# A change to a kernel

A Trainium2 kernel in raw Bass. Each change is traced through the code before it is run; then its result is given, and at the end why.

## The inputs

From the reference program:

~~~python
kernel_name = 'mk_conv_preact_d2_conv_nhwc768_r2_3e757d'
~~~

The reference program's inputs, by name, type and shape:

~~~text
x: float32 [4, 32, 32, 384]
L0_conv_in_proj_w: float32 [384, 384]
L0_conv_conv_w: float32 [192, 1, 3, 3]
L0_conv_conv_b: float32 [192]
L0_conv_x_proj_w: float32 [4, 56, 192]
L0_conv_dt_projs_w: float32 [4, 192, 24]
L0_conv_dt_projs_b: float32 [4, 192]
L0_conv_A_logs: float32 [768, 16]
L0_conv_Ds: float32 [768]
L0_conv_out_norm_g: float32 [192]
L0_conv_out_norm_b: float32 [192]
L0_conv_out_proj_w: float32 [384, 192]
L1_conv_router_w: float32 [4, 384]
L1_conv_router_b: float32 [4]
L1_conv_fc1_w: float32 [4, 96, 384]
L1_conv_fc1_b: float32 [4, 96]
L1_conv_fc2_w: float32 [4, 384, 96]
L1_conv_fc2_b: float32 [4, 384]
~~~

## The kernel

This version passes the check below. Parts that the changes do not touch are left out, as marked.

~~~python
from contextlib import ExitStack
import concourse.bass as bass
from concourse import mybir
F32 = mybir.dt.float32
BF16 = mybir.dt.bfloat16
ALU = mybir.AluOpType
ACT = mybir.ActivationFunctionType
AX_X = mybir.AxisListType.X
P = 128
BATCH = 4
HW = 32
L = HW * HW
# ... lines 13 to 15 left out
DI = 192
HALF = DI - P
# ... lines 18 to 37 left out
BLK = 8
# ... lines 39 to 43 left out
CARRIES = {(2, 11): 0, (2, 12): 1, (2, 14): 2, (2, 15): 3, (3, 8): 4, (3, 11): 5}
ROUND_AT = (7, 10, 13)
ROUNDS = 3
AHEAD = 2
LN2 = 0.693147
LOG_MAX = 80.0
Y_STORED = 16 * 3
LAST_U = UNITS - 1
KINDS = (2, 0, 1)
XD = ((0, 2, 1, 3), (0, 1, 2, 3))
def need(eng, semaphore, value):
    if isinstance(value, int) and value <= 0:
        return
    eng.wait_ge(semaphore, value)
def neighbours(chunk):
    assert C // GN_GROUPS <= P
    return [c for c in range(NC) if abs(c - chunk) <= 1]
def halves():
    return [slice(q * BANK, (q + 1) * BANK) for q in range(L // BANK)]
def unit_of(u):
    return u // 4, u // 2 % 2, u % 2
def chunks_of(u):
    order = [("Z", ch) for ch in range(4)] + [("BT", 0)]
    if u % 2 == 0:
        order += [("UT", ch) for ch in range(4)]
    return order + [("DUP", i) for i in range(2 * CG)]
CHUNK = {}
for _u in range(UNITS):
    for _what in chunks_of(_u):
        CHUNK[(_u, *_what)] = len(CHUNK)
def chunk_slot(what, i):
    return {"Z": (0, 1, 2, 3), "BT": (4,), "UT": (5, 7, 10, 13), "DUP": (15, 16, 17, 18, 19, 20)}[what][i]
def u_load(b, what):
    return 3 * b + ("flat", "turned", "skip").index(what)
def by_block(t):
    return t.rearrange("p (j k) -> p k j", k=BLK)
def turned_from(t):
    return t.rearrange("p (j k w) -> p k w j", k=BLK, w=HW)
def turned_to(t):
    return t.rearrange("p (k w j) -> p k w j", k=BLK, w=HW)
def load_rows(sp, d, keep, shared, u):
    b, o, s = unit_of(u)
    rows = keep["rows"]
    sp.dma_start(rows[0:R], d["xd"][b, o, s * PR:s * PR + R]).then_inc(shared["rows_in"], 16)
    sp.dma_start(rows[PR:PR + N], d["xd"][b, o, 2 * PR + s * N:2 * PR + (s + 1) * N]).then_inc(shared["rows_in"], 16)
def load_u(sp, d, keep, shared, b, what):
    part = slice(b % 2 * HALF, (b % 2 + 1) * HALF)
    src = d["u"][b // 2] if what == "skip" else d["ub"][b // 2, ("flat", "turned").index(what)]
    sp.dma_start(keep["u01"][:], src[b % 2]).then_inc(shared["u_in"], 16)
    for lh in range(2):
        dst, rest = keep["u2"][lh * HALF:(lh + 1) * HALF], src[2, part]
        if what == "skip":
            sp.dma_start(dst, rest[:, halves()[lh]]).then_inc(shared["u_in"], 16)
        else:
            sp.dma_start(dst.rearrange("c (k j) -> c k j", k=BLK),
                         rest.rearrange("c (k r j) -> c k r j", k=BLK, r=2)[:, :, lh]).then_inc(shared["u_in"], 16)
def round_cols(r):
    return slice(r * BANK, (r + 1) * BANK)
def tokens(t, blk):
    return t[:, blk * P:(blk + 1) * P]
class Units:
    def __init__(self, nc, ctx, keep, ys, shared):
        def sb(name, shape, dt=F32):
            return ctx.enter_context(nc.sbuf_tensor("m_" + name, shape, dt))
        def sem(name):
            return ctx.enter_context(nc.semaphore("m_" + name))
        self.nc, self.keep, self.shared = nc, keep, shared
        flat = {k: ys[k][:].rearrange("p a l -> p (a l)") for k in ("y0", "y1")}
        self.zs, self.ez = flat["y0"][:, 0:ROUNDS * BANK], flat["y0"][:, ROUNDS * BANK:]
        self.dt_of = self.zs.rearrange("p (k c) -> p k c", k=BLK)
        self.lnz = flat["y1"][:, 0:ROUNDS * BANK]
        self.dup = (ys["y1"], sb("dup", [P, CG, L]))
        self.wz = flat["y1"][:, ROUNDS * BANK:]
        self.ut = sb("ut", [P, BLK, DI])
        self.dtut = sb("dtut", [P, 2, BLK, DI])
        self.bt = sb("bt", [P, 2, N, BLK])
        self.amin = sb("amin", [P, UNITS // BATCH * STEPS])
        self.aneg = sb("aneg", [P, UNITS // BATCH * STEPS])
        self.dsum = sb("dsum", [P, 2])
        self.dd = keep["area"][:].rearrange("p a l -> p (a l)").rearrange("p (n k j) -> p n k j", n=N, k=BLK)
# ... lines 124 to 129 stand in the diff
        self.dsum_ready = sem("dsum_ready")
        self.abs_ready = sem("abs_ready")
        self.exp_ready = sem("exp_ready")
        self.w_ready = sem("w_ready")
        self.ln_ready = sem("ln_ready")
        self.short_ready = sem("short_ready")
        self.log_ready = sem("log_ready")
        self.floor_ready = sem("floor_ready")
        self.dt_ready = sem("dt_ready")
        self.dtu_ready = sem("dtu_ready")
        self.d_even = sem("d_even")
        self.d_odd = sem("d_odd")
        self.b_row = sem("b_row")
    def build_d(self, eng, tt, u, piece):
        eng.wait_ge(self.chunk_taken, CHUNK[u, "BT", 0] + 1)
        need(eng, self.b_row, STEPS * (u - 1) + 6 * (piece + 1) if u else 0)
        rows_n = slice(4 * piece, 4 * piece + 4)
        shape = [P, 4 * BLK, HALF]
        tt(self.dd[:, rows_n].rearrange("p n k j -> p (n k) j"),
           self.bt[:, u % 2, rows_n].rearrange("p n k -> p (n k)").unsqueeze(2).broadcast_to(shape),
           self.keep["mask"][:].unsqueeze(1).broadcast_to(shape), ALU.mult).then_inc(self.d_odd if piece % 2 else self.d_even, 1)
    def chunk(self, pe, u, what, i):
        b, o, s = unit_of(u)
        pm, rows, u01, u2, eye = self.pm, self.keep["rows"], self.keep["u01"], self.keep["u2"], self.keep["eye"]
        need(pe, self.chunk_taken, CHUNK[u, what, i])
        if what == "Z":
            pe.wait_ge(self.shared["rows_in"], 16 * 2 * (u + 1))
            for x in range(2):
                mm = pe.matmul(pm[:, x * DI:(x + 1) * DI], tokens(rows[0:R + 1], 2 * i + x), self.keep["wdt"][:, o + 2 * s],
                               start=True, stop=True)
        if what == "BT":
            for blk in range(BLK):
                mm = pe.transpose(pm[:, blk * N:(blk + 1) * N], tokens(rows[PR:PR + N], blk), eye[PR:PR + N, PR:PR + N])
        if what == "UT":
# ... lines 164 to 184 stand in the diff
        act.wait_ge(self.chunk_done, CHUNK[u, what, i] + 1)
        if what == "Z":
            need(act, self.dtu_ready, u)
            need(act, self.dt_ready, ROUNDS * u)
            dst, src = self.zs[:, 2 * DI * i:2 * DI * (i + 1)], pm[:, 0:2 * DI]
        if what == "BT":
            need(act, self.d_even, 2 * (u - 1))
            need(act, self.d_odd, 2 * (u - 1))
            dst = self.bt[:, u % 2].rearrange("p n k -> p k n")
            src = pm[:, 0:BLK * N].rearrange("p (k n) -> p k n", k=BLK)
        if what == "UT":
            need(act, self.dtu_ready, u)
            dst, src = self.ut[:, 2 * i:2 * i + 2], pm[:, 0:2 * DI].rearrange("p (x c) -> p x c", x=2)
        if what == "DUP":
            dst, src = self.dup[u % 2][:, i // 2, halves()[i % 2]], pm[:]
        if what == "Z" and u:
            nc.scalar.copy(dst, src)
            nc.scalar.activation(self.ez[:, 2 * DI * i:2 * DI * (i + 1)], src, ACT.Abs).then_inc(self.chunk_taken, 1)
        else:
            nc.scalar.copy(dst, src).then_inc(self.chunk_taken, 1)
    def exponent(self, act, u, part):
        nc, zs, ez = self.nc, self.zs, self.ez
        if part == 0:
            act.wait_ge(self.chunk_taken, CHUNK[u, "Z", 3] + 1)
            nc.scalar.activation(ez, zs, ACT.Abs).then_inc(self.abs_ready, 1)
        if part == 1:
            if u:
                act.wait_ge(self.chunk_taken, CHUNK[u, "Z", 3] + 1)
            else:
                act.wait_ge(self.abs_ready, 1)
            nc.scalar.activation(ez, ez, ACT.Exp, scale=-1.0).then_inc(self.exp_ready, 1)
        if part == 2:
            act.wait_ge(self.exp_ready, u + 1)
            nc.scalar.activation(self.wz, ez, ACT.Identity, bias=1.0).then_inc(self.w_ready, 1)
    def build_rows(self, act, u, piece, lo, hi):
        if lo == 0:
            act.wait_ge(self.chunk_taken, CHUNK[u, "BT", 0] + 1)
            need(act, self.b_row, STEPS * (u - 1) + 6 * (piece + 1) if u else 0)
        for at in range(lo, min(hi, 4 * BLK)):
            n, blk = 4 * piece + at // BLK, at % BLK
            row = self.nc.scalar.activation(self.dd[:, n, blk], self.keep["mask"][:], ACT.Identity,
                                            scale=self.bt[:, u % 2, n, blk:blk + 1])
        if hi >= 4 * BLK:
            row.then_inc(self.d_even, 1)
    def times_u(self, dve, u):
        dve.wait_ge(self.dt_ready, ROUNDS * (u + 1))
        dve.wait_ge(self.chunk_taken, CHUNK[u - u % 2, "UT", 3] + 1)
        need(dve, self.b_row, STEPS * (u - 1))
        self.nc.vector.tensor_tensor(self.dtut[:, u % 2].rearrange("p k c -> p (k c)"), self.zs, self.ut[:].rearrange("p k c -> p (k c)"),
                                     ALU.mult).then_inc(self.dtu_ready, 1)
class Norm:
    def __init__(self, nc, ctx, keep, ys):
        def sb(name, shape):
            return ctx.enter_context(nc.sbuf_tensor("n_" + name, shape, F32))
        def sem(name):
            return ctx.enter_context(nc.semaphore("n_" + name))
        self.nc, self.keep, self.ys = nc, keep, ys
        self.yt, self.sz = (ys[k][:].rearrange("p a l -> p (a l)").rearrange("p (t b c) -> p t b c", b=2, c=DI) for k in ("y1", "y0"))
        self.rest = keep["u01"][:].rearrange("p (t c) -> p t c", c=P)
        self.st = sb("st", [P, TT, 2, 6])
        self.mv = sb("mv", [P, TT, 2, 2])
        self.scale = sb("scale", [P, TT, 2])
        self.shift = sb("shift", [P, TT, 2])
        self.eps = sb("eps", [P, 1])
        self.y_in, self.sz_in = sem("y_in"), sem("sz_in")
        self.yt_done = sem("yt_done")
        self.yt_taken = sem("yt_taken")
        self.eps_ready = sem("eps_ready")
        self.stat_ready = sem("stat_ready")
        self.std_ready = sem("std_ready")
        self.shift_ready = sem("shift_ready")
        self.normal = sem("normal")
        self.gate_ready = sem("gate_ready")
        self.chain = sem("chain")
        self.links = 0
    def link(self, dve, ins):
        self.links += 1
        ins.then_inc(self.chain, 1)
        dve.wait_ge(self.chain, self.links)
    def turn(self, pe, ps, t):
        for kind in range(KIND):
            mm = pe.transpose(ps[:, kind * P:(kind + 1) * P], self.ys["y0"][:, kind, t * P:(t + 1) * P], self.keep["eye"][:])
        mm.then_inc(self.yt_done, 1)
    def take(self, act, ps, pair, t):
        act.wait_ge(self.yt_done, pair * TT + t + 1)
        self.nc.scalar.copy(self.yt[:, t, :, 0:P], ps[:, 0:2 * P].rearrange("p (b c) -> p b c", b=2))
        return self.nc.scalar.copy(self.yt[:, t, :, P:DI], ps[:, 2 * P:3 * P].rearrange("p (b c) -> p b c", b=2))
# ... lines 272 to 296 left out
    def gate(self, dve, pair, half):
        ts = slice(half * TT // 2, (half + 1) * TT // 2)
        whole = self.yt[:, ts].rearrange("p t b c -> p (t b) c")
        shape = [P, TT, DI]
# ... lines 301 to 305 left out
        tt(self.rest[:, ts].rearrange("p t (b c) -> p t b c", b=2), self.yt[:, ts, :, P:DI], self.sz[:, ts, :, P:DI], ALU.mult)
# ... lines 307 to 309 left out
def head(nc, d, keep, keep_from, ys, m, shared):
    with ExitStack() as ctx:
        def sb(name, shape, dt=F32):
            return ctx.enter_context(nc.sbuf_tensor("h_" + name, shape, dt))
        def sem(name):
            return ctx.enter_context(nc.semaphore("h_" + name))
        eye, gavg = keep["eye"], keep["gavg"]
# ... lines 317 to 327 left out
        zt = sb("zt", [P, TT, 2 * DI])
# ... lines 329 to 340 left out
        weights_in = {name: sem(f"{name}_in") for name in ("eye", "gavg", "win", "conv_p", "wx")}
# ... lines 342 to 379 left out
        def _(sp):
# ... lines 381 to 397 left out
            weights(eye=eye)
# ... lines 399 to 441 left out
        def _(pe):
            pe.wait_ge(weights_in["eye"], 16)
# ... lines 444 to 448 left out
            def transposes(b):
                pe.wait_ge(x_in[b], 16)
                for c in range(NC):
                    buf = big_for("T", b, c)
                    for t in range(TT):
                        mm = pe.transpose(buf[:, t * P:(t + 1) * P], xin[b % 2][:, t, c * P:(c + 1) * P], eye[:])
# ... lines 455 to 474 left out
            def in_proj_x(pair, kinds):
                pe.wait_ge(xn_ready, 2 * (pair + 1))
                pe.wait_ge(weights_in["win"], 16)
                for kind in kinds:
                    buf = big_for("X", pair, kind)
                    for q in halves():
# ... lines 481 to 483 left out
                        else:
                            for b in range(2):
                                for c in range(NC):
                                    mm = pe.matmul(buf[b * HALF:(b + 1) * HALF, q], win[:, c, P:DI], xn[b][:, c, q],
                                                   start=(c == 0), stop=(c == NC - 1))
                    mm.then_inc(xh_done, 1)
            def in_proj_z(pair, tiles):
                for t in tiles:
                    i = pair * TT + t
                    need(pe, z_ready, i - 1)
                    for b in range(2):
                        for c in range(NC):
                            mm = pe.matmul(pz[i % 2][:, b * DI:(b + 1) * DI], xn[b][:, c, t * P:(t + 1) * P], win[:, c, DI:C],
                                           start=(c == 0), stop=(c == NC - 1))
                    mm.then_inc(z_done, 1)
            def x_proj(pair, ats):
                pe.wait_ge(weights_in["wx"], 16)
                bufs = [big_for("P", pair, at) for at in ats]
                for q in halves():
# ... lines 503 to 506 left out
                    for at, buf in zip(ats, bufs):
                        o, b = XD[pair][at] // 2, XD[pair][at] % 2
                        rest_rows = slice(b * HALF, (b + 1) * HALF)
# ... lines 510 to 557 left out
        def _(act):
# ... lines 559 to 575 left out
            def silu_z(pair, tiles):
                for t in tiles:
# ... lines 578 to 580 left out
                    nc.scalar.activation(zt[:, t], pz[i % 2][:, 0:2 * DI], ACT.Silu).then_inc(z_ready, 1)
            def silu_conv(pair, kind):
# ... lines 583 to 590 left out
                nc.scalar.activation(xb[0].rearrange("p (k j) -> p k j", k=BLK), by_block(acc[:, kind]),
# ... lines 592 to 594 left out
            def take_xd(pair, at):
# ... lines 596 to 603 left out
                else:
                    nc.scalar.copy(dst[0:3 * PR].rearrange("p (k j) -> p k j", k=BLK), by_block(src[0:3 * PR]))
# ... lines 606 to 634 left out
            for part in range(3):
                m.exponent(act, 0, part)
# ... lines 637 to 666 left out
            m.build_rows(act, 0, 2, 0, 2 * BLK)
# ... lines 668 to 754 left out
def scan(nc, d, keep, ys, m, norm, shared):
    with ExitStack() as ctx:
        def sb(name, shape, dt=F32):
            return ctx.enter_context(nc.sbuf_tensor("s_" + name, shape, dt))
        def sem(name):
            return ctx.enter_context(nc.semaphore("s_" + name))
        eye, u01, u2 = (keep[k] for k in ("eye", "u01", "u2"))
        m.wz = sb("wz", [P, ROUNDS * BANK])[:]
        zs, ez, wz, pm, dd, dtut = m.zs, m.ez, m.wz, m.pm, m.dd, m.dtut
# ... lines 764 to 769 left out
        py = ctx.enter_context(nc.psum_tensor("s_py", [P, L], F32))
# ... lines 771 to 786 left out
        def flow(s):
            return slice(None, None, -1) if s else slice(None)
# ... lines 789 to 791 left out
        def _(sp):
            def load_crow(n):
# ... lines 794 to 796 left out
                for par in range(2):
                    row = d["xd"][b, o, 3 * PR + s * N + 2 * (n % NP) + par]
                    sp.dma_start(crow[par * HALF:(par + 1) * HALF, n % CROWS], row.partition_broadcast(HALF))\
                      .then_inc(crow_in[n % CROWS], 16)
            def store_y(b):
                sp.wait_ge(y_taken, 2 * (taken(b, 1) + 1))
                part = slice(b % 2 * HALF, (b % 2 + 1) * HALF)
                sp.dma_start(d["y"][b // 2, b % 2], y01[:]).then_inc(y_stored[b // 2], 16)
                rows = d["y"][b // 2, 2, part].rearrange("c (h x w) -> x c h w", x=2, w=HW // 2)
                for x in range(2):
                    sp.dma_start(rows[x], y2[x * HALF:(x + 1) * HALF].rearrange("c (h w) -> c h w", w=HW // 2))\
# ... lines 808 to 837 left out
        def _(pe):
            def spread_b(u, i):
# ... lines 840 to 847 left out
                for blk in range(BLK):
                    for r in range(2):
                        here = slice(r * HALF, (r + 1) * HALF)
                        for par in range(2):
                            mm = pe.matmul(pb[par * HALF:(par + 1) * HALF, step % 2, r * BANK + blk:(r + 1) * BANK:BLK],
                                           dtut[here, u % 2, blk, g * HALF:(g + 1) * HALF], dd[here, 2 * n + par, blk],
                                           start=True, stop=True)
                mm.then_inc(b_row, 1)
            def carry(b, piece, made):
                pe.wait_ge(y_added, made)
                if piece < 4:
                    q, w = halves()[piece // 2], piece % 2
                    mm = pe.matmul(py[:, q].rearrange("p (w h) -> p w h", h=HW)[:, w * HW // 4:(w + 1) * HW // 4], eye[:],
                                   y01[:].rearrange("p (h w) -> p w h", w=HW)[:, piece * HW // 4:(piece + 1) * HW // 4],
                                   start=False, stop=False)
                else:
                    for x in range(2):
                        lh = x ^ (piece - 4)
                        here, cols = slice(lh * HALF, (lh + 1) * HALF), slice(x * HW // 2, (x + 1) * HW // 2)
                        mm = pe.matmul(py2[x * HALF:(x + 1) * HALF].rearrange("p (w h) -> p w h", h=HW)[:, :, lh * HW // 2:(lh + 1) * HW // 2],
                                       eye[here, here], y2[here].rearrange("p (h w) -> p w h", w=HW)[:, cols], start=False, stop=False)
                mm.then_inc(y_carried, 1)
                pe.wait_ge(y_carried, len(CARRIES) * b + piece + 1)
            def add_y(n, part):
                b, o, s = unit_of(n // NP)
                first, last = n % (2 * NP) == 0, n % (2 * NP) == 2 * NP - 1
                if first and part == 0:
                    need(pe, y_taken, 2 * taken(b, o))
                at = n % TRIPLES * CG
                pe.wait_ge(hc_ready, 2 * n + (1 if part == 0 else 2))
                need(pe, y_added, CG * n + part)
                for r in range(2):
                    here = slice(r * HALF, (r + 1) * HALF)
                    into = (part + r) % CG
                    opens, closes = first and part == (0, 0, 1)[into], last and part == (2, 1, 2)[into]
                    for x in range(2):
                        if into < 2:
                            dst, src = py[x * HALF:(x + 1) * HALF, halves()[into]], h[here, at + x, halves()[into]]
                        else:
                            dst, src = py2[x * HALF:(x + 1) * HALF], h[here, at + 2, halves()[x]]
                        mm = pe.matmul(dst, eye[here, here], src, start=opens, stop=closes)
# ... lines 889 to 892 left out
            for u in range(UNITS):
                for i in range(STEPS):
# ... lines 895 to 905 left out
                    elif 6 <= i < 6 + TT:
# ... lines 907 to 911 left out
                        norm.turn(pe, pm, t)
# ... lines 913 to 915 left out
        def _(act):
            def logarithm(u, r):
# ... lines 918 to 920 left out
                nc.scalar.activation(pm[:], ez[:, round_cols(r)], ACT.Ln, bias=1.0).then_inc(ln_ready, 1)
            def share(k):
                return 4 * BLK * k // 12
# ... lines 924 to 940 left out
            for u in range(UNITS):
                b, o, s = unit_of(u)
                for i in range(STEPS):
# ... lines 944 to 962 left out
                    if u == LAST_U and 6 <= i < 6 + TT:
                        norm.take(act, pm, 0, i - 6).then_inc(norm.yt_taken, 1)
# ... lines 965 to 968 left out
        def _(dve):
            def softplus(u, r, part):
                at = round_cols(r)
                count = ROUNDS * u + r + 1
                if part == 0:
                    dve.wait_ge(w_ready, u + 1)
                    dve.wait_ge(ln_ready, count)
                    nc.vector.scalar_tensor_tensor(pm[:], wz[:, at], -1.0, pm[:], ALU.add, ALU.subtract).then_inc(short_ready, 1)
                if part == 1:
                    dve.wait_ge(short_ready, count)
                    nc.vector.tensor_tensor(pm[:], ez[:, at], pm[:], ALU.subtract).then_inc(log_ready, 1)
                if part == 2:
                    dve.wait_ge(log_ready, count)
                    nc.vector.scalar_tensor_tensor(pm[:], ez[:, at], LN2, pm[:], ALU.mult, ALU.max).then_inc(floor_ready, 1)
                if part == 3:
                    dve.wait_ge(floor_ready, count)
                    nc.vector.scalar_tensor_tensor(zs[:, at], zs[:, at], 0.0, pm[:], ALU.max, ALU.add).then_inc(dt_ready, 1)
            def take_y(b):
# ... lines 987 to 990 left out
                nc.vector.scalar_tensor_tensor(y01[:], u01[:], dsum[:, 0:1], py[:], ALU.mult, ALU.add).then_inc(y_taken, 1)
                nc.vector.scalar_tensor_tensor(y2[:], u2[:], dsum[:, 1:2], py2[:], ALU.mult, ALU.add).then_inc(y_taken, 1)
# ... lines 993 to 1026 left out
        def _(pool):
            def times_c(n, groups):
# ... lines 1029 to 1031 left out
                here = h[:, at + groups.start:at + groups.stop]
                nc.gpsimd.tensor_tensor(here, here, c.unsqueeze(1).broadcast_to([P, groups.stop - groups.start, L]),
# ... lines 1034 to 1042 left out
def tail(nc, d, keep, ys, norm, shared):
    with ExitStack() as ctx:
        def sb(name, shape, dt=F32):
            return ctx.enter_context(nc.sbuf_tensor("t_" + name, shape, dt))
        def sem(name):
            return ctx.enter_context(nc.semaphore("t_" + name))
        eye, gavg, wout, gam, bet, wr, rb, b1, b2, spread, eyeb = (
            keep[k] for k in ("eye", "gavg", "wout", "gam", "bet", "wr", "rb", "b1", "b2", "spread", "eyeb"))
# ... lines 1051 to 1140 left out
        sums = [s for s in order if s[0] in ("STA", "STB", "LG")]
# ... lines 1142 to 1144 left out
        def together(b):
            return slice(b, BATCH) if b >= 2 else slice(b, b + 1)
# ... lines 1147 to 1158 left out
        def _(sp):
            def load_xt(b, dst, chunks):
                sp.dma_start(dst, d["xt"][b, chunks].rearrange("c p l -> p c l")).then_inc(xt_in[b], 16)
            load_xt(0, area[:, 0:NC], slice(0, NC))
            load_xt(1, area[:, NC:2 * NC], slice(0, NC))
            load_xt(3, area[:, 2 * NC:BLK], slice(0, 2))
            load_xt(3, xt3[:].unsqueeze(1), slice(2, NC))
# ... lines 1166 to 1171 left out
            load_xt(2, area[:, 0:NC], slice(0, NC))
# ... lines 1173 to 1182 left out
        def _(pe):
# ... lines 1184 to 1186 left out
            def gated_back(pair, kind, half):
                pe.wait_ge(norm.gate_ready, 2 * pair + half + 1)
                for t in range(half * TT // 2, (half + 1) * TT // 2):
                    mm = pe.transpose(big_of("BK", pair, kind)[:, t * P:(t + 1) * P], norm.gated(t, kind), eye[:])
# ... lines 1191 to 1194 left out
            def project_rest(b, c, q):
                r = slice(b % 2 * HALF, (b % 2 + 1) * HALF)
# ... lines 1197 to 1234 left out
            def logits(b):
                pe.wait_ge(small_taken, little.index(("LR", b)) + 1)
                need(pe, lg_ready, b)
                for j in range(TURN):
                    mm = pe.transpose(stat[:, LOGITS + j * P:LOGITS + (j + 1) * P], lrow[:, j * P:(j + 1) * P], eye[:])
# ... lines 1240 to 1258 left out
            def second_layer(b, t):
# ... lines 1260 to 1263 left out
                tok = slice(t * P, (t + 1) * P)
# ... lines 1265 to 1268 left out
                for c in range(NC):
                    mm = pe.matmul(ps[:, c * P:(c + 1) * P], x1[:, b, c, tok], eye[:], start=False, stop=(c == NC - 1),
# ... lines 1271 to 1478 left out
def kept(nc, ctx, d):
    def sb(name, shape, dt=F32):
        return ctx.enter_context(nc.sbuf_tensor("k_" + name, shape, dt))
    keep = dict(
        eye=sb("eye", [P, P]), eyeb=sb("eyeb", [P, P], BF16), gavg=sb("gavg", [P, NC * NC, P]),
        wout=sb("wout", [P, 2, C]),
        gam=sb("gam", [P, DI]), bet=sb("bet", [P, DI]), wr=sb("wr", [P, NC, PR]), rb=sb("rb", [P, EXPERTS]),
# ... lines 1486 to 1488 left out
    keep["area"] = sb("area", [P, BLK, L])
    keep["rows"] = sb("rows", [2 * PR, L])
    keep["ones"] = keep["rows"][R:R + 1]
    keep["u01"] = sb("u01", [P, L])
    keep["u2"] = sb("u2", [P, BANK])
    keep["wdt"] = sb("wdt", [R + 1, DIRS, DI])
    keep["apar"] = sb("apar", [P, DIRS * STEPS])
    keep["dpar"] = sb("dpar", [P, 2, DIRS])
    keep["mask"] = sb("mask", [P, HALF])
# ... lines 1498 to 1501 left out
def bass_vision_mamba_moe(nc, x, eye, win, wx, gavg, conv_p, ones, wdt, apar, dpar, mask, wout, ln_g, ln_b, wr, rb, w1, b1, w2, b2, spread, eyeb, out):
    def scratch(name, shape, dt=F32):
        return nc.dram_tensor("scratch_" + name, shape, dt, kind="Internal").ap()
    d = dict(
        x=x.rearrange("b h w c -> b (h w) c"), eye=eye, win=win, wx=wx, gavg=gavg, conv_p=conv_p, ones=ones, wdt=wdt,
        apar=apar, dpar=dpar, mask=mask, wout=wout, ln_g=ln_g, ln_b=ln_b, wr=wr, rb=rb, w1=w1, b1=b1, w2=w2, b2=b2, spread=spread, eyeb=eyeb,
        out=out.rearrange("b h w c -> b (h w) c"),
        xt=scratch("xt", (BATCH, NC, P, L)), sz=scratch("sz", (PAIRS, P, TT, 2 * DI)),
# ... lines 1510 to 1513 left out
        def sem(name):
            return ctx.enter_context(nc.semaphore(name))
# ... lines 1516 to 1529 left out
def lay_out(np, a):
# ... lines 1531 to 1533 left out
    o["eye"] = np.eye(P, dtype=f)
# ... lines 1535 to 1541 left out
    for r in range(2):
        w = xw[2 * r:2 * r + 2]
        for at, part in ((r * PR, slice(0, R)), (2 * PR + r * N, slice(R, R + N)), (3 * PR + r * N, slice(R + N, R + 2 * N))):
            cols = slice(at, at + part.stop - part.start)
            wx[:, 0, :, cols] = w[:, 0:P, part]
            wx[:, 1, 0:HALF, cols] = wx[:, 1, HALF:P, cols] = w[:, P:, part]
# ... lines 1548 to 1551 left out
    cp = np.concatenate([by_kind(a["L0_conv_conv_w"].reshape(DI, 9).T), by_kind(a["L0_conv_conv_b"][None])], -1)
    o["conv_p"] = np.ascontiguousarray(cp.transpose(1, 0, 2))
    wdt = np.zeros((R + 1, DIRS, DI), f)
# ... lines 1555 to 1557 left out
    logs = a["L0_conv_A_logs"].reshape(DIRS, CG, HALF, NP, 2)
    o["apar"] = np.ascontiguousarray(logs.transpose(4, 2, 0, 1, 3).reshape(P, DIRS * STEPS))
    skips = a["L0_conv_Ds"].reshape(DIRS, DI)
    o["dpar"] = np.ascontiguousarray(by_kind(skips)[[0, 2]].transpose(1, 0, 2))
    o["mask"] = np.concatenate([np.eye(HALF, dtype=f)] * 2)
# ... lines 1563 to 1578 left out
    o["eyeb"] = o["eye"].astype(np.dtype("bfloat16"))
    return o
_INS = ["x", "eye", "win", "wx", "gavg", "conv_p", "ones", "wdt", "apar", "dpar", "mask", "wout", "ln_g", "ln_b", "wr", "rb", "w1", "b1", "w2",
# ... lines 1582 to 1600 left out
~~~

## The check

Each version is built for the chip and then run in the instruction-level simulator with its race detector on. The run must end, and the outputs must be finite and agree with the reference within bounds. A version can fail by a data race, a semaphore race, a deadlock, NaN or inf, wrong values, a read of memory that it has not written, or a refusal by the build. The simulator fills memory that was never written with NaN and refuses most reads of bytes that still belong to an earlier tile. The race detector takes semaphore waits and drains, with what follows from them, as order. Queue order serves between TensorE's matmuls and transposes, except in the row-tile case below; on another engine it does not order a compute instruction's write after an earlier compute instruction's read, whatever the distance. It also counts as data races, when nothing orders them, two engines on one PSUM bank and 32-partition quadrant, reads included; two matmuls from different row tiles of one tiling mode into one bank and quadrant; and two Pool instructions in which different Q7 cores both read or both write the same 16 partitions, the cores being counted from each operand's start partition. A wait on an engine's compute instruction covers its earlier compute instructions. Most reads of SBUF or PSUM bytes last written under another tensor's name are refused, padding included.

## Change 1, to the kernel above

~~~diff
--- before.py
+++ after.py
@@ -124,6 +124,7 @@
         self.pm = ctx.enter_context(nc.psum_tensor("m_pm", [P, BANK], F32))
         self.chunk_done = sem("chunk_done")
         self.chunk_taken = sem("chunk_taken")
+        self.straight_done = sem("straight_done")
         self.amin_ready = sem("amin_ready")
         self.aexp_ready = sem("aexp_ready")
         self.aneg_ready = sem("aneg_ready")
@@ -164,21 +165,28 @@
             if u and i:
                 need(pe, self.dt_ready, ROUNDS * u + i - 1)
             pe.wait_ge(self.shared["u_in"], 16 * 3 * (u_load(b, ("flat", "turned")[o]) + 1))
-            for lh in range(2):
-                part = slice(lh * HALF, (lh + 1) * HALF)
+            for swap in range(2):
                 for x in range(2):
                     blk = 2 * i + x
-                    pe.matmul(pm[part, x * DI + P:(x + 1) * DI], u2[part, blk * HALF:(blk + 1) * HALF], eye[part, part],
-                              start=True, stop=True)
-                mm = pe.transpose(pm[:, lh * DI:lh * DI + P], tokens(u01[:], 2 * i + lh), eye[:])
+                    for toks in range(2):
+                        out = slice(toks * HALF, (toks + 1) * HALF)
+                        part = slice((toks ^ swap) * HALF, (toks ^ swap) * HALF + HALF)
+                        if swap == 0:
+                            pe.matmul(pm[out, x * DI + P:(x + 1) * DI], u2[out, blk * HALF:(blk + 1) * HALF], eye[out, out],
+                                      start=True, stop=True)
+                        mm = pe.matmul(pm[out, x * DI + part.start:x * DI + part.stop], tokens(u01[part], blk)[:, out], eye[part, part],
+                                       start=True, stop=True)
+                if swap == 0:
+                    mm.then_inc(self.straight_done, 1)
+                    pe.wait_ge(self.straight_done, 4 * (u // 2) + i + 1)
         if what == "DUP":
             pe.wait_ge(self.dt_ready, ROUNDS * (u + 1))
             g, r = i // 2, i % 2
             here = slice(r * HALF, (r + 1) * HALF)
             for blk in range(BLK):
-                group = self.dt_of[here, blk, g * HALF:(g + 1) * HALF]
-                pe.matmul(pm[HALF:P, blk::BLK], group, eye[here, here], start=True, stop=True)
-                mm = pe.transpose(pm[0:HALF, blk::BLK], group, eye[here, here])
+                for par in range(2):
+                    mm = pe.matmul(pm[par * HALF:(par + 1) * HALF, blk::BLK], self.dt_of[here, blk, g * HALF:(g + 1) * HALF], eye[here, here],
+                                   start=True, stop=True)
         mm.then_inc(self.chunk_done, 1)
     def take_chunk(self, act, u, what, i):
         nc, pm = self.nc, self.pm
~~~

### Trace

1. Hunks in order.
- Hunk 1 adds the semaphore `straight_done`.
- Hunk 2a rewrites "UT" in `chunk`. The full 128x128 `pe.transpose` of `u01` tokens becomes 64x64 matmuls against `eye[part, part]`, in two phases `swap` 0 and 1. The `u2` matmuls move into `swap == 0`. An increment of and a wait on `straight_done` stand between the phases. It touches `pm` (one bank), `u01`, `u2`, `eye` and `chunk_done`.
- Hunk 2b, "DUP": the transpose into `pm[0:HALF, blk::BLK]` becomes a matmul, and the halves are written in the order par 0, par 1. It touches `pm`, `dt_of` and `eye`.

2. Shapes. DI = 192, P = 128, HALF = 64. The definition of BANK is left out. `dst.rearrange("c (k j) -> c k j", k=BLK)` on `u2` and `u2[..., blk*HALF:(blk+1)*HALF]` with blk up to 7 need 512 columns, and `halves()` gives L // BANK = 2 slices, so BANK = 512. `pm` is [128, 512] fp32, one 2 KiB bank. The largest UT column is 2*192 = 384, inside it.

3. Values of UT. The old code wrote `pm[t, x*192 + c] = u01[c, blk*128 + t]` for c in 0..127. The new matmul has lhsT `tokens(u01[part], blk)[:, out]`, 64 partitions by 64 columns, and rhs `eye[part, part]`, the 64x64 identity. The result is `pm[out.start + m, x*192 + part.start + n] = u01[part.start + n, blk*128 + out.start + m]`. This is the matching block of the transpose. Pairs (out, part): swap 0 gives (0:64, 0:64) and (64:128, 64:128), swap 1 gives (0:64, 64:128) and (64:128, 0:64). All four blocks are covered for each x. For i = 0, blk is 0 and 1; for i = 3, blk is 6 and 7, with columns up to 1023 of `u01` [128, 1024]. The `u2` matmul is the old one with `part` renamed `out`, issued for both toks and both x. Columns 0:384 are fully written on all 128 partitions before `take_chunk` reads `pm[:, 0:2 * DI]`.

4. Is the move from transpose to fp32 matmul a numerical loss? Each output is one product with 1.0 plus zeros, accumulated in fp32. The Trainium skill does not say how fp32 operands are rounded in the array. The printed lines show no low-precision operand: `u01`, `u2` and `eye` are allocated by `sb` with the default F32. A NaN in a column would spread through the zeros, but every `u01` element read here also went through the old transpose, after the same `u_in` wait, into `pm`, where the ScalarE copy read it, and that version passed.

5. Do the `start=True` flags damage neighbours? The Trainium skill, "PSUM — Partial Sum Buffer", states that such a matmul clears the written-bits over the bank and its quadrants but not the data. Every matmul here has `start=True, stop=True` and overwrites its own block. Nothing accumulates, so the earlier blocks survive.

6. Operand legality. lhsT and rhs both start at `part.start`, 0 or 64. The output starts at `out.start`, 0 or 64. The Trainium skill, "TensorE: Matmul & The Clock Gate", puts the row tile at the operands' start partition and the column tile at the output's start partition, at 0/32/64/96. Tiles (0,0), (64,64), (64,0) and (0,64) all qualify. Each output is 64 columns of fp32 in PSUM.

7. Do two row tiles meet in one bank and quadrant within a phase? Swap 0, toks 0: `u2[0:64]` and `u01[0:64]` are both row tile 0 and write partitions 0:64, quadrants 0 and 1. Toks 1: both are row tile 64 and write quadrants 2 and 3. So each quadrant sees one row tile. Swap 1, toks 0: row tile 64 into quadrants 0 and 1. Toks 1: row tile 0 into quadrants 2 and 3. Again each quadrant sees one row tile.

8. Across the phases quadrants 0 and 1 go from row tile 0 to row tile 64, which is the hazard the check names. `mm.then_inc(self.straight_done, 1)` sits on the last swap 0 matmul (x = 1, toks = 1), and `pe.wait_ge(self.straight_done, ...)` precedes every swap 1 matmul. The check holds that a wait on an engine's compute instruction covers its earlier compute instructions, so the row tile 0 matmuls are covered too, provided the count is right.

9. The count. `chunks_of` adds UT only when `u % 2 == 0`, four chunks each, one increment per chunk. u = 0, i = 0: one increment, wait 1. u = 0, i = 3: wait 4. u = 2, i = 0: the fifth increment, wait 4*1 + 0 + 1 = 5. A middle unit u = 8, i = 2: 16 + 3 = 19. With BATCH = 4 and b = u // 4 the last even unit is 14: i = 3 gives 28 + 4 = 32. This needs UT chunks issued once each in CHUNK order. The call sites are left out. The printed `need(pe, self.chunk_taken, CHUNK[u, what, i])` and `act.wait_ge(self.chunk_done, CHUNK[u, what, i] + 1)` already count chunks in that order, and `chunk_slot` gives UT the rising slots 5, 7, 10, 13. The wait equals the increment just issued, so it is neither unreachable nor met early.

10. Semaphore race? Only TensorE increments `straight_done`, and it waits for each increment before issuing the next. One increment alone can meet each value. After the loop, `mm` is the last swap 1 matmul, so `mm.then_inc(self.chunk_done, 1)` goes on a different instruction from the `straight_done` increment. `chunk_done` still rises once per chunk.

11. Neighbours across chunks. Swap 1 of chunk i leaves row tile 64 in quadrants 0 and 1, and swap 0 of chunk i + 1 uses row tile 0 there. `need(pe, self.chunk_taken, CHUNK[u, what, i])` waits for the ScalarE copy, which waited on `chunk_done` of the last matmul, so the chain orders them. CHUNK of any UT chunk is at least 5, so `need` does not skip. The waits on `dt_ready` and `u_in` are kept, and the removed block held no wait.

12. DUP values. The old transpose wrote `group.T` into partitions 0:64, and the new par 0 matmul gives `group.T @ eye[here, here]`, the same. Par 1 equals the old matmul. `blk::BLK` gives 64 columns, and blk 0..7 cover all 512. With i = 5, g = 2 and the slice is 128:192 of `dt_of`, whose last axis is 3*512/8 = 192.

13. DUP row tiles. `here` is fixed by r = i % 2 for the whole chunk, so all 16 matmuls share one row tile and queue order serves. The next chunk switches row tile behind the `chunk_taken` wait. The strided fp32 output addresses single 4-byte elements in one bank, and start flags clear only bits, as in step 5.

14. Space. One semaphore is added against the 256 on the core, of which some are reserved. The total cannot be formed, since declarations are left out. No SBUF or PSUM is added.

15. Weighing. No step reached a fault. The riskiest new access is the swap 1 matmul from row tile 64 into quadrants 0 and 1 of `pm` after row tile 0 wrote them, and `pe.wait_ge(self.straight_done, 4 * (u // 2) + i + 1)` closes it. The version should pass.

Verdict before the run: it passes the check (chance of passing: 88 in 100).

### Result

The version passed the check.

## Why change 1 passed

A near version failed with a data race:

~~~text
PsumBankConflict: PSUM bank conflict (core 0): PE WRITE(m_pm) and the earlier PE WRITE(m_pm) both use PSUM bank 0, partitions 0-31, and nothing orders them: the earlier instruction is PE instruction #283 and engine PE is only synchronized with PE instructions through #276. PSUM collision: two Tensor Engine matmuls from different row tiles (stationary operands at SBUF partitions 0 and 64, tiling mode 64x64) write the same PSUM bank quadrant (partitions 0-63 and 0-63) without ordering. The PE array runs different row tiles of one tiling mode concurrently; on trn2 this is NRT error 1004 (PSUM_COLLISION) at 4 or more fp32 columns per matmul and silently wrong sums at 1-2 columns.
[cut]
~~~

From that version to this one:

~~~diff
--- before.py
+++ after.py
@@ -125,4 +125,5 @@
         self.chunk_done = sem("chunk_done")
         self.chunk_taken = sem("chunk_taken")
+        self.straight_done = sem("straight_done")
         self.amin_ready = sem("amin_ready")
         self.aexp_ready = sem("aexp_ready")
@@ -165,15 +166,18 @@
                 need(pe, self.dt_ready, ROUNDS * u + i - 1)
             pe.wait_ge(self.shared["u_in"], 16 * 3 * (u_load(b, ("flat", "turned")[o]) + 1))
-            for x in range(2):
-                blk = 2 * i + x
-                for toks in range(2):
-                    out = slice(toks * HALF, (toks + 1) * HALF)
-                    pe.matmul(pm[out, x * DI + P:(x + 1) * DI], u2[out, blk * HALF:(blk + 1) * HALF], eye[out, out], start=True, stop=True)
-                for swap in range(2):
+            for swap in range(2):
+                for x in range(2):
+                    blk = 2 * i + x
                     for toks in range(2):
                         out = slice(toks * HALF, (toks + 1) * HALF)
                         part = slice((toks ^ swap) * HALF, (toks ^ swap) * HALF + HALF)
+                        if swap == 0:
+                            pe.matmul(pm[out, x * DI + P:(x + 1) * DI], u2[out, blk * HALF:(blk + 1) * HALF], eye[out, out],
+                                      start=True, stop=True)
                         mm = pe.matmul(pm[out, x * DI + part.start:x * DI + part.stop], tokens(u01[part], blk)[:, out], eye[part, part],
                                        start=True, stop=True)
+                if swap == 0:
+                    mm.then_inc(self.straight_done, 1)
+                    pe.wait_ge(self.straight_done, 4 * (u // 2) + i + 1)
         if what == "DUP":
             pe.wait_ge(self.dt_ready, ROUNDS * (u + 1))
~~~

The risk was the "UT" chunk, where 64x64 matmuls replace the transpose and `pm` is one bank. Partitions 0:64 get writes from row tile 0 (`u2[out, ...]` and `u01[part]` at `swap == 0`) and from row tile 64 (`u01[part]` at swap 1).

The deciding rule stands in the message and in the Trainium skill, "PSUM — Partial Sum Buffer": matmuls from different row tiles of one tiling mode must not write one bank and quadrant unordered. Both give error 1004 at 4 or more fp32 columns; these write 64.

The near version ran `for swap in range(2):` inside the `x` loop with no wait. Its message names operands at partitions 0 and 64, both writing partitions 0-63 of `m_pm`. The pair is likely the swap 1, toks 0 matmul and an earlier row tile 0 matmul.

Here `swap` is outermost, so each quadrant sees one row tile per phase. `mm.then_inc(self.straight_done, 1)` sits on the last swap 0 matmul, and `pe.wait_ge(self.straight_done, 4 * (u // 2) + i + 1)` holds swap 1 back: 1 to 4 at u = 0, 5 at u = 2, i = 0. Between chunks `need(pe, self.chunk_taken, ...)` orders the switch back. On the chip: not run.

The trace in hindsight. Step 8 decided it, with step 7 for the tiles within a phase, step 9 for the count (1, 4, 5, 19 and 32 recount correctly) and step 11 across chunks. Step 2 inferred BANK = 512 without its definition; step 9 relied on left-out call sites and on 16 units inferred from `unit_of`; step 14 could not total the semaphores. The pass settles, for the simulator, that the count matches the call order, that the added semaphore fits and that the fp32 identity matmuls of step 4 stay within bounds. Their rounding on the chip is not run.

To carry over. When a full transpose is split into 64x64 matmuls into one PSUM bank, list the row tile (operand start partition) and output quadrants of each matmul. Check that every change of row tile on a quadrant follows a TensorE wait that covers the last earlier matmul, directly or through another engine that waited for it, or an explicit drain, and recount the wait's value per trip.
